# First recurrence step: earlier next-step messages for tiles 0–4, spread over two PSUM banks

A Trainium2 kernel in raw Bass, reviewed for correctness before it was run.

## The reference

~~~python
import numpy as np
import jax
import jax.numpy as jnp
def _softmax(x, axis=-1):
    return jax.nn.softmax(x, axis=axis)
def _gelu(x):
    return jax.nn.gelu(x, approximate=True)
def _silu(x):
    return jax.nn.silu(x)
def _sigmoid(x):
    return jax.nn.sigmoid(x)
def _layernorm(x, axis=-1, eps=1e-05):
    m = jnp.mean(x, axis=axis, keepdims=True)
    v = jnp.var(x, axis=axis, keepdims=True)
    return (x - m) / jnp.sqrt(v + eps)
def _scatter_add(tgt, idx, src, axis=0):
    return tgt.at[idx].add(src)
def _segment_sum(src, seg, n):
    return jax.ops.segment_sum(src, seg, n)
kernel_name = 'mk_gnn_preln_d1_gnn_r32_934935'
def setup_inputs(seed: int=0):
    np.random.seed(seed)
    _w = jnp.asarray
    def _rec_inputs():
        import jax
        import jax.numpy as jnp
        _gk = jax.random.key(seed)
        x = -0.0003713 + 1 * jax.random.normal(jax.random.fold_in(_gk, 1), (3125, 128), jnp.float32)
        _s = jax.random.randint(jax.random.fold_in(_gk, 2), (50000,), 0, 3125, jnp.int32)
        _d = jax.random.randint(jax.random.fold_in(_gk, 3), (50000,), 0, 3125, jnp.int32)
        _loop = jnp.arange(3125, dtype=jnp.int32)
        src = jnp.concatenate([_s, _d, _loop])
        dst = jnp.concatenate([_d, _s, _loop])
        _o = jnp.argsort(dst, stable=True)
        src = src[_o]
        dst = dst[_o]
        return (x, src, dst)
    x, src, dst = _rec_inputs()
    def _L0_gnn_setup():
        import jax, jax.numpy as jnp
        import numpy as np
        N_NODES = 3125
        N_EDGES = 18750
        H = 128
        NUM_STEPS = 5
        key = jax.random.key(seed)
        ks = jax.random.split(key, 8)
        s = 0.05
        return {'x': jax.random.normal(ks[0], (N_NODES, H), dtype=jnp.float32), 'edge_index': jax.random.randint(ks[1], (2, N_EDGES), 0, N_NODES, dtype=jnp.int64), 'W_msg': jax.random.normal(ks[2], (H, H), dtype=jnp.float32) * s, 'b_msg': jax.random.normal(ks[3], (H,), dtype=jnp.float32) * s, 'W_ih': jax.random.normal(ks[4], (3 * H, H), dtype=jnp.float32) * s, 'W_hh': jax.random.normal(ks[5], (3 * H, H), dtype=jnp.float32) * s, 'b_ih': jax.random.normal(ks[6], (3 * H,), dtype=jnp.float32) * s, 'b_hh': jax.random.normal(ks[7], (3 * H,), dtype=jnp.float32) * s}
    _L0_gnn_all = _L0_gnn_setup()
    _L0_gnn_in = {k: v for k, v in _L0_gnn_all.items() if k in ('W_msg', 'b_msg', 'W_ih', 'W_hh', 'b_ih', 'b_hh')}
    del _L0_gnn_all
    return {'x': x, 'src': src, 'dst': dst, 'L0_gnn_W_msg': _L0_gnn_in['W_msg'], 'L0_gnn_b_msg': _L0_gnn_in['b_msg'], 'L0_gnn_W_ih': _L0_gnn_in['W_ih'], 'L0_gnn_W_hh': _L0_gnn_in['W_hh'], 'L0_gnn_b_ih': _L0_gnn_in['b_ih'], 'L0_gnn_b_hh': _L0_gnn_in['b_hh']}
def reference(x, src, dst, L0_gnn_W_msg, L0_gnn_b_msg, L0_gnn_W_ih, L0_gnn_W_hh, L0_gnn_b_ih, L0_gnn_b_hh):
    import jax
    import jax.numpy as jnp
    def _L0_gnn_ref(x, edge_index, W_msg, b_msg, W_ih, W_hh, b_ih, b_hh):
        import jax, jax.numpy as jnp
        import numpy as np
        N_NODES = 3125
        N_EDGES = 18750
        H = 128
        NUM_STEPS = 5
        num_nodes = x.shape[0]
        row, col = (edge_index[0], edge_index[1])
        def step(h, _):
            messages = h[col] @ W_msg.T + b_msg
            agg = jax.ops.segment_sum(messages, row, num_segments=num_nodes)
            gi = agg @ W_ih.T + b_ih
            gh = h @ W_hh.T + b_hh
            i_r, i_z, i_n = jnp.split(gi, 3, axis=-1)
            h_r, h_z, h_n = jnp.split(gh, 3, axis=-1)
            r = jax.nn.sigmoid(i_r + h_r)
            z = jax.nn.sigmoid(i_z + h_z)
            n = jnp.tanh(i_n + r * h_n)
            h_new = (1.0 - z) * n + z * h
            return (h_new, None)
        h, _ = jax.lax.scan(step, x, None, length=NUM_STEPS)
        return h
    edge_index = jnp.stack([src, dst])
    h = jnp.maximum(_layernorm(x, axis=-1), 0.0)
    x = x + _L0_gnn_ref(h, edge_index, L0_gnn_W_msg, L0_gnn_b_msg, L0_gnn_W_ih, L0_gnn_W_hh, L0_gnn_b_ih, L0_gnn_b_hh)
    return x
_drawn_inputs = setup_inputs
def setup_inputs(seed=0):
    import zlib
    import numpy as np
    out = dict(_drawn_inputs(seed))
    spreads = {}
    factors = {}
    for name, (base, spread) in spreads.items():
        noise = np.random.default_rng([zlib.crc32(name.encode()), seed]).standard_normal(out[name].shape)
        drawn = base * np.exp(spread * noise) if base else spread * noise
        out[name] = jnp.asarray(drawn.astype(out[name].dtype))
    for name, factor in factors.items():
        out[name] = (out[name] * factor).astype(out[name].dtype)
    return out
~~~

## The kernel before

This version passed the check below.

Parts that the change does not touch are left out, as marked.

~~~python
import concourse.bass as bass
from concourse import mybir
from contextlib import ExitStack
def gnn_gated_recurrent_kernel(nc, x, src, dst, W_msg, b_msg, W_ih, W_hh, b_ih, b_hh, out):
    f32, f16, i32 = mybir.dt.float32, mybir.dt.float16, mybir.dt.int32
    ALU, ACT, AX = mybir.AluOpType, mybir.ActivationFunctionType, mybir.AxisListType
    N, H = x.shape
    E = src.shape[0]
    STEPS = 5
    P = 128
    NCH = (N + P - 1) // P
    LASTP = N - (NCH - 1) * P
    TW = 512
    NT = (N + TW - 1) // TW
    TQ = TW // P
    RS = N + 1
    WIDTH = [min(TW, N - TW * j) for j in range(NT)]
    CHUNKS = [[(k, min(P, N - P * k)) for k in range(TQ * j, min(TQ * j + TQ, NCH))] for j in range(NT)]
    BLK = 5
    NB = N // BLK
    RH = 25
    RL = N // RH
    SW, LW = 128, RL + 1
    CAP = 256
    NS = CAP // P
    BG = 125
    NG = NB // BG
    SEG = 256
    NSMP = E // SEG
    BATCH = 4
    GRP = 25
    NGRP = NB // GRP
    SIZES = [BATCH] * (GRP // BATCH) + [GRP % BATCH]
    BPG = len(SIZES)
    SLOT = [b % 4 for b in range(BPG)]
    PRIOR = [3, 3, 3, 7, 4, 4, 4]
    HI_AFTER = [2 * j + 1 for j in range(NT)]
    assert TQ == 4 and HI_AFTER[-1] < 2 * BPG and 4 * BPG >= NCH
    LATE = 3
    LAG = LATE + 1
    EARLY = 4
    DIV_MUL, DIV_SHIFT = 4195, 19
    assert N == NB * BLK == RH * RL and NB == NG * BG and BLK * RH == 125
    assert all((r * DIV_MUL) >> DIV_SHIFT == r // RL for r in range(N)) and N * DIV_MUL < 2 ** 24
    ET = E // 125
    UN = 3
    assert NGRP % 2 == 1 and (NCH - LATE) % 2 == 0
    assert ET * 125 == E and ET % UN == 0 and STEPS % 2 == 1
    adj_dram = nc.dram_tensor("adj_scratch", [N, N], f16).ap()
    counts_dram = adj_dram.rearrange("(b c) (h l) -> (c h) b l", c=BLK, l=RL)
    msg_dram = nc.dram_tensor("msg_scratch", [N, H], f32).ap()
    with ExitStack() as ctx:
        def sb(name, shape, dt):
            return ctx.enter_context(nc.sbuf_tensor(name, shape, dt))
        def sem(name):
            return ctx.enter_context(nc.semaphore(name))
# ... lines 57 to 87 left out
        bnst = carve(NCH * 6).rearrange("p (k s) -> p k s", s=6)
        bnmv = carve(NCH * 2).rearrange("p (k s) -> p k s", s=2)
        lnve, lnsd, lnrs, lnnm = (carve(NCH) for _ in range(4))
        smp_i = carve(NSMP, i32)
        smp_f = carve(NSMP)
        junk = carve(SEG * 2)
        seg_i = carve(NG * SEG, i32).rearrange("p (g e) -> p g e", g=NG)
        seg_f = carve(NG * SEG).rearrange("p (g e) -> p g e", g=NG)
        dst_i = carve(NG * CAP, i32).rearrange("p (g e) -> p g e", g=NG)
        src_i = carve(NG * CAP, i32).rearrange("p (g e) -> p g e", g=NG)
        cl_f = carve(NG * CAP).rearrange("p (g e) -> p g e", g=NG)
        rm_i = carve(NG * CAP, i32).rearrange("p (g e) -> p g e", g=NG)
        rh_i = carve(NG * CAP, i32).rearrange("p (g e) -> p g e", g=NG)
        sk_f = carve(NG * CAP).rearrange("p (g e) -> p g e", g=NG)
        sc_f = carve(NG * CAP).rearrange("p (g e) -> p g e", g=NG)
        lk_f = carve(NG * CAP).rearrange("p (g e) -> p g e", g=NG)
        blk_i = carve(NG, i32)
        off_i = carve(NG, i32)
        start_i = carve(NG, i32)
        blk_f, cnt_a, off_f, cnt_b, start_f = (small[:, 5 * i:5 * i + 5] for i in range(5))
        nlow, nhigh, ndiff, onecol, nval = (small[:, 25 + 5 * i:30 + 5 * i] for i in range(5))
        assert take[0] < (NCH - LATE) * RS // 2
        keys = work[:, :, :].rearrange("p a b -> p (a b)").bitcast(f16)
        skey = keys[:, 0:NB * NS * 2]
        lkey = keys[:, NB * NS * 2:2 * NB * NS * 2]
        OHN = BATCH * NS
        oh_mem = [adj[:, (NCH - LATE) * RS + i * OHN * (SW + LW):] for i in range(4)]
        ohS = [m[:, 0:OHN * SW].rearrange("p (t j) -> p t j", t=OHN) for m in oh_mem]
        ohL = [m[:, OHN * SW:OHN * (SW + LW)].rearrange("p (t j) -> p t j", t=OHN) for m in oh_mem]
        assert 4 * OHN * (SW + LW) <= LATE * RS and 2 * GRP * RL <= NCH * 2 * H
        stage = msgs[:, NCH * 2 * H:NCH * 2 * H + 2 * GRP * RL]
        g_iota = early[:, 0:N]
        g_one = early[:, N:2 * N]
        g_dst = early[:, 2 * N:2 * N + ET].bitcast(i32)
        g_srci = early[:, 2 * N + ET:2 * N + 2 * ET].bitcast(i32)
        g_src = early[:, 2 * N + 2 * ET:2 * N + 3 * ET]
        g_msg = early[:, 7 * ET + 2 * N:7 * ET + 2 * N + H]
        g_agg = early[:, 8 * ET + 2 * N:8 * ET + 3 * N]
        g_node = early[:, 8 * ET + 3 * N:8 * ET + 3 * N + NCH * H]
        ps = ctx.enter_context(nc.psum_tensor("ps", [P, 8, TW], f32))
        psAgg = [ps[:, 0, :], ps[:, 1, :]]
        psR, psZ, psI, psH, psM = (ps[:, i, :] for i in range(2, 7))
        psX = ps[:, 7, :]
        blkps = [ps[:, 2 + i, :].rearrange("p (b j) -> p b j", j=P) for i in range(4)]
        FIRST = [EARLY] + list(range(EARLY)) + list(range(EARLY + 1, NT))
        acc0 = {j: ps[:, bank, :] for j, bank in enumerate((0, 1, 7, 6, 3, 0, 1))}
        assert EARLY == 4 and NT == 7
        init_bank = [(0, 1, 6)[j % 3] for j in range(NT)]
        g_psA = [ps[:, i, :] for i in range(NT)]
        consts = sem("consts")
        x_padded = sem("x_padded")
        x_loaded = sem("x_loaded")
        w_loaded = sem("w_loaded")
        b_loaded = sem("b_loaded")
        smp_loaded = sem("smp_loaded")
        smp_conv = sem("smp_conv")
        smp_spread = sem("smp_spread")
        coarse_off = sem("coarse_off")
        seg_loaded = sem("seg_loaded")
        fine_off = sem("fine_off")
        win_loaded = [sem(f"win_loaded{g}") for g in range(NG)]
        dv = sem("dv")
        ln_var = sem("ln_var")
        ln_sd = sem("ln_sd")
        ln_scale = sem("ln_scale")
        x_normed = sem("x_normed")
        xT_ready = sem("xT_ready")
        h0_ready = sem("h0_ready")
        wT_ready = sem("wT_ready")
        wT_copied = sem("wT_copied")
        wm_scaled = sem("wm_scaled")
        b_split = sem("b_split")
        dv_msg_pad = sem("dv_msg_pad")
        keys_ready = sem("keys_ready")
        keyT_ready = sem("keyT_ready")
        skey_copied = sem("skey_copied")
        lkey_copied = sem("lkey_copied")
        chunk_summed = sem("chunk_summed")
        msgs_moved = sem("msgs_moved")
        nval_ready = sem("nval_ready")
        nval_summed = sem("nval_summed")
        flag_ready = sem("flag_ready")
        onehots_ready = sem("onehots_ready")
        blocks_done = sem("blocks_done")
        counts_staged = sem("counts_staged")
        stage_written = [sem("stage_written_even"), sem("stage_written_odd")]
        adj_loaded = sem("adj_loaded")
        late_loaded = [sem(f"late_loaded{i}") for i in range(LATE)]
        last_cleared = sem("last_cleared")
        agg_done = sem("agg_done")
        aggT_ready = sem("aggT_ready")
        r_summed = sem("r_summed")
        z_summed = sem("z_summed")
        n_summed = sem("n_summed")
        r_ready = sem("r_ready")
# ... lines 183 to 187 left out
        z_times = sem("z_times")
        h_ready = sem("h_ready")
        msg_done = sem("msg_done")
        msg_hi = sem("msg_hi")
        msg_lo = sem("msg_lo")
        x_again = sem("x_again")
        outT_done = sem("outT_done")
# ... lines 195 to 215 left out
        def _(sp):
# ... lines 217 to 242 left out
            with sp.If(fast):
# ... lines 244 to 248 left out
                for j in range(NT):
                    sp.wait_ge(out_added, j + 1)
                    k0, n = CHUNKS[j][0][0], len(CHUNKS[j])
                    if WIDTH[j] == TW:
                        sp.dma_start(out[TW * j:TW * (j + 1), :].rearrange("(k p) f -> p k f", p=P),
# ... lines 254 to 257 left out
            with sp.Else():
# ... lines 259 to 270 left out
                sp.wait_ge(agg_done, past(STEPS * NT))
                sp.wait_ge(h_ready, past(STEPS * NT))
                sp.dma_start(node[:, 0:NCH - 1, :], x[0:(NCH - 1) * P, :].rearrange("(k p) f -> p k f", p=P)
                             ).then_inc(x_again, 16)
# ... lines 275 to 345 left out
        def _(v):
            for started in (n_arg, h_ready, g_node_ready):
                v.sem_inc(started, 1)
            chain = [0]
# ... lines 350 to 405 left out
            nc.vector.memset(msgs[:, mpart(0, NCH - 1, 0):mpart(0, NCH - 1, 2)], 0.0).then_inc(dv_msg_pad, 1)
            def lo_part(m, par, j, bank=6):
                v.wait_ge(msg_hi, m + 1)
                rows, n, k0 = CHUNKS[j][-1][1], len(CHUNKS[j]), CHUNKS[j][0][0]
                tile = msgs[0:rows, mpart(par, k0, 0):mpart(par, k0 + n, 0)].rearrange("p (k a f) -> p k a f", a=2, f=H)
                nc.vector.tensor_tensor(tile[:, :, 1, :], ps[0:rows, bank, 0:n * H].rearrange("p (k f) -> p k f", f=H),
                                        tile[:, :, 0, :], ALU.subtract).then_inc(msg_lo, 1)
            def edge_keys(g):
                v.wait_ge(win_loaded[g], 32)
# ... lines 415 to 456 left out
            def lo_after(i):
                if i - 2 in HI_AFTER:
                    j = HI_AFTER.index(i - 2)
                    lo_part(j, 0, j, init_bank[j])
            for b in range(BPG):
                onehots(b, b * OHN * 2, b - 3 if b >= 4 else None)
                lo_after(b)
            for b in range(BPG):
                onehots(b, GRP * NS * 2 + b * OHN * 2, BPG + b - PRIOR[b] + 1)
                lo_after(BPG + b)
            lo_after(2 * BPG + 1)
            v.wait_ge(nval_summed, 1)
            nc.vector.tensor_scalar(flag[0:1, 0:1], psX[0:1, 0:1], float(E), None, ALU.is_equal).then_inc(flag_ready, 1)
            with v.Fori(2, NGRP) as g:
                for b in range(BPG):
                    onehots(b, g * (GRP * NS * 2) + b * OHN * 2, g * BPG + (b - PRIOR[b] + 1))
            v.wait_ge(flag_ready, 1)
            fast = v.value_load(flag[0:1, 0:1], min_val=0, max_val=1)
            def gates(g, cols, w):
                v.wait_ge(r_ready, past(g + 1))
                v.wait_ge(n_summed, g + 1)
                v.wait_ge(n_ready, past(g))
                nc.vector.scalar_tensor_tensor(out=tS[:, 0:w], in0=psH[:, 0:w], scalar=bcol[:, 5:6], in1=rS[:, 0:w],
                                               op0=ALU.add, op1=ALU.mult).then_inc(gated, 1)
                v.wait_ge(gated, g + 1)
                nc.vector.tensor_tensor(tS[:, 0:w], psI[:, 0:w], tS[:, 0:w], ALU.add).then_inc(n_arg, 1)
                v.wait_ge(n_ready, past(g + 1))
                h = hT[:, cols:cols + w]
                nc.vector.tensor_tensor(rS[:, 0:w], h, nS[:, 0:w], ALU.subtract).then_inc(h_minus_n, 1)
                v.wait_ge(h_minus_n, g + 1)
                v.wait_ge(z_ready, past(g + 1))
                nc.vector.tensor_tensor(rS[:, 0:w], rS[:, 0:w], zS[:, 0:w], ALU.mult).then_inc(z_times, 1)
                v.wait_ge(z_times, g + 1)
                nc.vector.tensor_tensor(h, rS[:, 0:w], nS[:, 0:w], ALU.add).then_inc(h_ready, 1)
            with v.If(fast):
                v.wait_ge(blocks_done, NGRP * BPG)
                nc.vector.memset(adj[:, (NCH - 1) * RS:NCH * RS], 0.0).then_inc(last_cleared, 1)
                v.wait_ge(stage_written[0], 32 * (NGRP // 2 + 1))
                v.wait_ge(stage_written[1], 32 * (NGRP // 2))
                def move_messages(s):
                    v.wait_ge(agg_done, past(NT * (s + 1)))
                    v.wait_ge(msg_lo, NT * (s + 1) + EARLY)
                    nc.vector.tensor_copy(msgs[:, mpart(0, 0, 0):mpart(0, TQ * EARLY, 0)],
                                          msgs[:, mpart(1, 0, 0):mpart(1, TQ * EARLY, 0)]).then_inc(msgs_moved, 1)
                def first_step():
                    for g in range(EARLY + 1):
                        gates(g, TW * FIRST[g], TW)
                    lo_part(NT, 1, 0)
                    lo_part(NT + 1, 1, 1)
                    gates(NT - 2, TW * (NT - 2), TW)
                    lo_part(NT + 2, 1, 2)
                    lo_part(NT + 3, 1, 3)
                    move_messages(0)
                    lo_part(NT + 4, 0, 4)
                    gates(NT - 1, TW * (NT - 1), WIDTH[NT - 1])
                def step(s, last):
                    g0 = s * NT
                    lo_part(g0 + NT - 2, 0, NT - 2)
                    lo_part(g0 + NT - 1, 0, NT - 1)
                    for j in range(NT):
                        gates(g0 + j, TW * j, WIDTH[j])
                        if last:
                            if j >= 1:
                                add_x(j - 1)
                        elif 1 <= j <= EARLY:
                            lo_part(g0 + NT + j - 1, 1, j - 1)
                            if j == EARLY:
                                move_messages(s)
                        elif j == NT - 2:
                            lo_part(g0 + NT + j - 1, 0, j - 1)
                    if last:
                        add_x(NT - 1)
                xres = msgs[:, mpart(1, 0, 0):].bitcast(f32).rearrange("p (k f) -> p k f", f=H)
                def add_x(j):
                    v.wait_ge(outT_done, j + 1)
                    if j == 0:
                        v.wait_ge(x_again, 32)
                    rows, n, k0 = CHUNKS[j][-1][1], len(CHUNKS[j]), CHUNKS[j][0][0]
                    nc.vector.tensor_tensor(xres[0:rows, k0:k0 + n, :],
                                            psM[0:rows, 0:n * H].rearrange("p (k f) -> p k f", f=H),
                                            xres[0:rows, k0:k0 + n, :], ALU.add).then_inc(out_added, 1)
                first_step()
                with v.Fori(1, STEPS - 1) as s:
                    step(s, False)
                step(STEPS - 1, True)
            with v.Else():
                v.wait_ge(g_edges, 32)
                nc.vector.tensor_copy(g_src[0:125, :], g_srci[0:125, :]).then_inc(g_conv, 1)
                v.wait_ge(g_conv, 1)
                v.wait_ge(g_consts, 1)
                node = g_node.rearrange("p (k f) -> p k f", f=H)
                with v.Fori(0, STEPS) as s:
                    for j in range(NT):
                        rows, n, k0 = CHUNKS[j][-1][1], len(CHUNKS[j]), CHUNKS[j][0][0]
                        v.wait_ge(g_node_sum, s * NT + j + 1)
                        v.wait_ge(agg_done, past(NT * s))
                        nc.vector.tensor_copy(node[0:rows, k0:k0 + n, :],
                                              psM[0:rows, 0:n * H].rearrange("p (k f) -> p k f", f=H)
                                              ).then_inc(g_node_ready, 1)
                    with v.Fori(0, ET) as t:
                        v.wait_ge(g_tile_done, past(s * ET + t))
# ... lines 558 to 567 left out
                for j in range(NT):
                    rows, n, k0 = CHUNKS[j][-1][1], len(CHUNKS[j]), CHUNKS[j][0][0]
                    v.wait_ge(outT_done, j + 1)
                    nc.vector.tensor_tensor(node[0:rows, k0:k0 + n, :],
# ... lines 572 to 574 left out
        def _(act):
# ... lines 576 to 589 left out
            nc.scalar.activation(bm2[:, :], ps[0:2, 1, 3 * P:4 * P], ACT.Copy).then_inc(wT_copied, 1)
            def hi_part(m, par, j, bank=6):
                act.wait_ge(msg_done, m + 1)
                rows, n, k0 = CHUNKS[j][-1][1], len(CHUNKS[j]), CHUNKS[j][0][0]
                tile = msgs[0:rows, mpart(par, k0, 0):mpart(par, k0 + n, 0)].rearrange("p (k a f) -> p k a f", a=2, f=H)
                nc.scalar.activation(tile[:, :, 0, :], ps[0:rows, bank, 0:n * H].rearrange("p (k f) -> p k f", f=H),
                                     ACT.Copy).then_inc(msg_hi, 1)
            def copy_lkey(g):
                act.wait_ge(keyT_ready, g + 1)
# ... lines 599 to 607 left out
                                     ).then_inc(h0_ready, 1)
            for g in range(2, NG):
                copy_lkey(g)
            act.wait_ge(dv_msg_pad, 1)
            def stage_batch(b, par, ready, free=None):
                act.wait_ge(blocks_done, ready)
                if b == 0 and free is not None:
                    act.wait_ge(stage_written[par], free)
                col = (par * GRP + b * BATCH) * RL
                nc.scalar.activation(stage[0:125, col:col + SIZES[b] * RL].rearrange("p (b j) -> p b j", j=RL),
                                     blkps[SLOT[b]][0:125, 0:SIZES[b], 0:RL], ACT.Copy).then_inc(counts_staged, 1)
            for g in range(2):
                for b in range(BPG):
                    stage_batch(b, g, g * BPG + b + 1)
                    if g * BPG + b in HI_AFTER:
                        j = HI_AFTER.index(g * BPG + b)
                        hi_part(j, 0, j, init_bank[j])
            for b in range(BPG):
                stage_batch(b, 0, 2 * BPG + b + 1, 32)
            with act.Fori(3, NGRP - 1, 2) as g:
                for b in range(BPG):
                    stage_batch(b, 1, g * BPG + b + 1, 16 * (g - 1))
                for b in range(BPG):
                    stage_batch(b, 0, g * BPG + BPG + b + 1, 16 * (g + 1))
            act.wait_ge(flag_ready, 1)
            fast = act.value_load(flag[0:1, 0:1], min_val=0, max_val=1)
            def gates(g, w):
                act.wait_ge(r_summed, g + 1)
                act.wait_ge(h_ready, past(g))
                nc.scalar.activation(rS[:, 0:w], psR[:, 0:w], ACT.Sigmoid, bias=brz[:, 0:1]).then_inc(r_ready, 1)
                act.wait_ge(z_summed, past(g + 1))
                nc.scalar.activation(zS[:, 0:w], psZ[:, 0:w], ACT.Sigmoid, bias=brz[:, 1:2]).then_inc(z_ready, 1)
                act.wait_ge(n_arg, past(g + 1))
                nc.scalar.activation(nS[:, 0:w], tS[:, 0:w], ACT.Tanh, bias=bcol[:, 2:3]).then_inc(n_ready, 1)
            with act.If(fast):
                def evac(g, w, bank):
                    act.wait_ge(agg_done, past(g + 1))
                    act.wait_ge(z_summed, past(g))
                    nc.scalar.activation(aggT[:, 0:w], bank[:, 0:w], ACT.Identity, scale=invs
                                         ).then_inc(aggT_ready, 1)
                act.wait_ge(stage_written[0], 32 * (NGRP // 2 + 1))
                act.wait_ge(stage_written[1], 32 * (NGRP // 2))
                def first_step():
                    evac(0, TW, acc0[FIRST[0]])
                    for g in range(EARLY + 1):
                        evac(g + 1, TW, acc0[FIRST[g + 1]])
                        gates(g, TW)
                    hi_part(NT, 1, 0)
                    hi_part(NT + 1, 1, 1)
                    evac(NT - 1, WIDTH[NT - 1], acc0[NT - 1])
                    gates(NT - 2, TW)
                    hi_part(NT + 2, 1, 2)
                    hi_part(NT + 3, 1, 3)
                    hi_part(NT + 4, 0, 4)
                    gates(NT - 1, WIDTH[NT - 1])
                def step(s, last):
                    g0 = s * NT
                    hi_part(g0 + NT - 2, 0, NT - 2)
                    hi_part(g0 + NT - 1, 0, NT - 1)
                    evac(g0, TW, psAgg[0])
                    for j in range(NT):
                        if j < NT - 1:
                            evac(g0 + j + 1, WIDTH[j + 1], psAgg[(j + 1) % 2])
                        gates(g0 + j, WIDTH[j])
                        if not last and 1 <= j < NT - 1:
                            hi_part(g0 + NT + j - 1, 1 if j <= EARLY else 0, j - 1)
                first_step()
                with act.Fori(1, STEPS - 1) as s:
                    step(s, False)
                step(STEPS - 1, True)
            with act.Else():
                with act.Fori(0, STEPS) as s:
                    for j in range(NT):
                        gates(s * NT + j, WIDTH[j])
        @block.tensor
        def _(pe):
            for started in (z_summed, agg_done, g_tile_done):
                pe.sem_inc(started, 1)
            pe.wait_ge(smp_conv, 1)
            pe.wait_ge(consts, 6)
            nc.tensor.matmul(psX[0:BG, 0:NSMP], ones[0:1, 0:BG], smp_f[0:1, :], start=True, stop=True
                             ).then_inc(smp_spread, 1)
            pe.wait_ge(wm_scaled, 1)
            for i in range(7):
                nc.tensor.transpose(ps[:, i // 4, (i % 4) * P:(i % 4 + 1) * P], wnat[:, i, :], ident[:, :])
            pe.wait_ge(b_split, 1)
            nc.tensor.matmul(ps[0:2, 1, 3 * P:4 * P], bhl[:, :], ident[:, :], start=True, stop=True
                             ).then_inc(wT_ready, 1)
            def node_product(chunks, bank=6):
                for k, rows in chunks:
                    to = ps[0:rows, bank, (k % TQ) * H:(k % TQ + 1) * H]
                    nc.tensor.matmul(to, hT[:, P * k:P * k + rows], WmT[:, :], start=True, stop=False)
                    last = nc.tensor.matmul(to, ones2[0:2, 0:rows], bm2[0:2, :], start=False, stop=True)
                return last
            def edge_key_transposes(g):
                pe.wait_ge(keys_ready, g + 1)
                if g >= 1:
                    pe.wait_ge(skey_copied, g)
                    pe.wait_ge(lkey_copied, g)
                for bank, key in ((4, sc_f), (5, lk_f)):
                    for t in range(NS):
# ... lines 709 to 713 left out
            for j in range(NT):
                pe.wait_ge(x_normed, CHUNKS[j][-1][0] + 1)
                if j >= 2:
                    pe.wait_ge(h0_ready, j - 1)
                for k, rows in CHUNKS[j]:
                    last = nc.tensor.transpose(ps[:, 2 + j % 2, (k % TQ) * P:(k % TQ) * P + rows], xs[0:rows, k, :],
                                               ident[0:rows, 0:rows])
# ... lines 721 to 747 left out
            def first_messages(g):
                def beside(b):
                    i = g * BPG + b
                    j = i // 2
                    if i % 2 == 0 and j >= 3:
                        pe.wait_ge(msg_lo, j - 2)
                    two = [c for c in CHUNKS[j] if c[0] in (2 * i, 2 * i + 1)]
                    if two:
                        last = node_product(two, init_bank[j])
                        if two[-1] == CHUNKS[j][-1]:
                            last.then_inc(msg_done, 1)
                return beside
            EARLY_SUMS = [(part, j) for part in range(2) for j in range(EARLY)]
# ... lines 761 to 767 left out
            def early_sums(k, start=False):
                def beside(b):
                    if b == 0:
                        pe.wait_ge(adj_loaded, 16 * k + 16)
                    sum_chunk(k, EARLY_SUMS[b:b + 1] if b < BPG - 1 else EARLY_SUMS[b:], start)
                return beside
            count_group(0, first_messages(0))
            count_group(1, first_messages(1))
            with pe.Fori(2, LAG) as g:
                count_group(g)
            pe.wait_ge(flag_ready, 1)
            pe.wait_ge(msg_lo, NT)
            count_group(LAG, early_sums(0, start=True))
            with pe.Fori(LAG + 1, NGRP) as g:
                count_group(g, early_sums(g - LAG))
            pe.wait_ge(counts_staged, NGRP * BPG)
            for k in range(NGRP - LAG):
                for part in range(2):
                    nc.tensor.matmul(acc0[EARLY], msgs[:, mpart(0, k, part):mpart(0, k, part) + H],
                                     adj[:, k * RS + TW * EARLY:k * RS + TW * (EARLY + 1)],
                                     start=(k == 0 and part == 0), stop=False, skip_group_check=True)
            for k in range(NGRP - LAG, NCH - LATE):
                pe.wait_ge(adj_loaded, 16 * (k + 1))
                sum_chunk(k, EARLY_SUMS)
            fast = pe.value_load(flag[0:1, 0:1], min_val=0, max_val=1)
            def gru_products(g, j, src_agg):
                w = WIDTH[j]
                h = hT[:, TW * j:TW * j + w]
                pe.wait_ge(r_ready, past(g))
                nc.tensor.matmul(psR[:, 0:w], WhhT[:, 0, :], h, start=True, stop=False)
                nc.tensor.matmul(psR[:, 0:w], WihT[:, 0, :], src_agg, start=False, stop=True).then_inc(r_summed, 1)
                pe.wait_ge(n_arg, past(g))
                nc.tensor.matmul(psH[:, 0:w], WhhT[:, 2, :], h, start=True, stop=True)
                nc.tensor.matmul(psI[:, 0:w], WihT[:, 2, :], src_agg, start=True, stop=True).then_inc(n_summed, 1)
                pe.wait_ge(z_ready, past(g))
                nc.tensor.matmul(psZ[:, 0:w], WhhT[:, 1, :], h, start=True, stop=False)
                nc.tensor.matmul(psZ[:, 0:w], WihT[:, 1, :], src_agg, start=False, stop=True).then_inc(z_summed, 1)
            def out_transpose(j):
                for k, rows in CHUNKS[j]:
                    last = nc.tensor.transpose(psM[0:rows, (k % TQ) * H:(k % TQ + 1) * H], hT[:, P * k:P * k + rows],
                                               ident[:, :])
                last.then_inc(outT_done, 1)
            with pe.If(fast):
                def messages(m, j):
                    pe.wait_ge(msg_hi, m)
                    pe.wait_ge(msg_lo, m)
                    node_product(CHUNKS[j]).then_inc(msg_done, 1)
                def aggregate(j, k0, k1, waits={}, bank=None):
                    w = WIDTH[j]
                    bank = psAgg[j % 2] if bank is None else bank
                    for k in range(k0, k1):
                        if k in waits:
                            pe.wait_ge(msg_lo, waits[k])
                        for part in range(2):
                            last = nc.tensor.matmul(bank[:, 0:w], msgs[:, mpart(0, k, part):mpart(0, k, part) + H],
                                                    adj[:, k * RS + TW * j:k * RS + TW * j + w],
                                                    start=(k == 0 and part == 0), stop=(k == NCH - 1 and part == 1))
                    if k1 == NCH:
                        last.then_inc(agg_done, 1)
                def gru(g, j):
                    pe.wait_ge(aggT_ready, past(g + 1))
                    gru_products(g, j, aggT[:, 0:WIDTH[j]])
                def first_step():
                    def complete(j, k0=NCH - LATE):
                        for k in range(k0, NCH):
                            if j == FIRST[0] and k >= NCH - LATE:
                                pe.wait_ge(late_loaded[k - NCH], 16)
                            for part in range(2):
                                last = nc.tensor.matmul(acc0[j], msgs[:, mpart(0, k, part):mpart(0, k, part) + H],
                                                        adj[:, k * RS + TW * j:k * RS + TW * (j + 1)], start=False,
                                                        stop=(k == NCH - 1 and part == 1), skip_group_check=True)
                        last.then_inc(agg_done, 1)
                    complete(FIRST[0], NGRP - LAG)
                    complete(FIRST[1])
                    gru(0, FIRST[0])
                    for j in FIRST[2:EARLY + 1]:
                        complete(j)
                    t5 = NT - 2
                    gru(1, FIRST[1])
                    aggregate(t5, 0, 8, bank=acc0[t5])
                    gru(2, FIRST[2])
                    aggregate(t5, 8, 16, bank=acc0[t5])
                    gru(3, FIRST[3])
                    aggregate(t5, 16, NCH, bank=acc0[t5])
                    gru(4, FIRST[4])
                    aggregate(NT - 1, 0, NCH, bank=acc0[NT - 1])
                    pe.wait_ge(h_ready, past(3))
                    messages(NT, 0)
                    messages(NT + 1, 1)
                    gru(5, t5)
                    pe.wait_ge(h_ready, past(5))
                    messages(NT + 2, 2)
                    messages(NT + 3, 3)
                    messages(NT + 4, 4)
                def step(s, last):
                    g0 = s * NT
                    waits = {TQ * j: g0 + j + 1 for j in range(EARLY, NT)}
                    pe.wait_ge(aggT_ready, past(g0))
                    pe.wait_ge(msgs_moved, s)
                    aggregate(0, 0, 6, waits)
                    gru(g0 - 1, NT - 1)
                    aggregate(0, 6, 14, waits)
                    pe.wait_ge(h_ready, past(g0 - 1))
                    messages(g0 + NT - 2, NT - 2)
                    aggregate(0, 14, 18, waits)
                    pe.wait_ge(h_ready, past(g0))
                    messages(g0 + NT - 1, NT - 1)
                    aggregate(0, 18, NCH, waits)
                    for j in range(NT):
                        if j < NT - 1:
                            if j >= 1:
                                pe.wait_ge(aggT_ready, past(g0 + j))
                            aggregate(j + 1, 0, NCH)
                        if last or j < NT - 1:
                            gru(g0 + j, j)
                        if 1 <= j < NT - 1:
                            pe.wait_ge(h_ready, past(g0 + j))
                            if last:
                                if j >= 2:
                                    pe.wait_ge(out_added, j - 1)
                                out_transpose(j - 1)
                            else:
                                messages(g0 + NT + j - 1, j - 1)
                first_step()
                with pe.Fori(1, STEPS - 1) as s:
                    step(s, False)
                step(STEPS - 1, True)
                for j in range(NT - 2, NT):
                    pe.wait_ge(h_ready, past(NT * (STEPS - 1) + j + 1))
                    pe.wait_ge(out_added, j)
                    out_transpose(j)
            with pe.Else():
                with pe.Fori(0, STEPS) as s:
                    pe.wait_ge(h_ready, past(s * NT))
                    for j in range(NT):
                        pe.wait_ge(g_node_ready, past(s * NT + j))
                        node_product(CHUNKS[j]).then_inc(g_node_sum, 1)
                    pe.wait_ge(g_node_ready, past(s * NT + NT))
                    def edges(u, i, first=False, final=False):
                        pe.wait_ge(g_gathered[i], s * (16 * ET // UN) + 16 * u + 16)
                        pe.wait_ge(g_onehot, s * ET + u * UN + (i + 1))
# ... lines 909 to 925 left out
                    for j in range(NT):
                        gru_products(s * NT + j, j, g_agg[:, TW * j:TW * j + WIDTH[j]])
                pe.wait_ge(h_ready, past(STEPS * NT))
                for j in range(NT):
                    if j >= 1:
                        pe.wait_ge(out_added, j)
                    out_transpose(j)
_INS = ['x', 'src', 'dst', 'L0_gnn_W_msg', 'L0_gnn_b_msg', 'L0_gnn_W_ih', 'L0_gnn_W_hh', 'L0_gnn_b_ih', 'L0_gnn_b_hh']
_OUTS = [((3125, 128), 'float32')]
def kernel(**inputs):
# ... lines 936 to 941 left out
    for name in _INS:
        a = _np.ascontiguousarray(inputs[name])
        arrays[f"in_{name}_dram"] = a
        args.append(nc.dram_tensor(f"in_{name}_dram", a.shape, _mybir.dt.from_np(a.dtype), kind="ExternalInput").ap())
    for i, (shape, dtype) in enumerate(_OUTS):
        dt = _mybir.dt.from_np(_np.dtype(dtype))
        args.append(nc.dram_tensor(f"out_{i}_dram", shape, dt, kind="ExternalOutput").ap())
# ... lines 949 to 953 left out
~~~

## The change

The change starts the next step's message products earlier in the first GRU step. It alternates them between PSUM banks 7 and 6, which are free once the early aggregates held there have been copied out. With two banks the tensor engine can form one tile's messages while the scalar and vector engines still split the previous tile's into high and low halves. The move of the double-buffered messages also comes earlier, ahead of tile 5's gates.

~~~diff
--- before.py
+++ after.py
@@ -131,8 +131,9 @@
         blkps = [ps[:, 2 + i, :].rearrange("p (b j) -> p b j", j=P) for i in range(4)]
         FIRST = [EARLY] + list(range(EARLY)) + list(range(EARLY + 1, NT))
         acc0 = {j: ps[:, bank, :] for j, bank in enumerate((0, 1, 7, 6, 3, 0, 1))}
         assert EARLY == 4 and NT == 7
+        next_bank = (7, 6, 7, 6, 7)
         init_bank = [(0, 1, 6)[j % 3] for j in range(NT)]
         g_psA = [ps[:, i, :] for i in range(NT)]
         consts = sem("consts")
         x_padded = sem("x_padded")
@@ -500,15 +501,15 @@
                                           msgs[:, mpart(1, 0, 0):mpart(1, TQ * EARLY, 0)]).then_inc(msgs_moved, 1)
                 def first_step():
                     for g in range(EARLY + 1):
                         gates(g, TW * FIRST[g], TW)
-                    lo_part(NT, 1, 0)
-                    lo_part(NT + 1, 1, 1)
+                        if g == EARLY - 1:
+                            lo_part(NT, 1, 0, next_bank[0])
+                    for j in range(1, EARLY):
+                        lo_part(NT + j, 1, j, next_bank[j])
+                    move_messages(0)
                     gates(NT - 2, TW * (NT - 2), TW)
-                    lo_part(NT + 2, 1, 2)
-                    lo_part(NT + 3, 1, 3)
-                    move_messages(0)
-                    lo_part(NT + 4, 0, 4)
+                    lo_part(NT + EARLY, 0, EARLY, next_bank[EARLY])
                     gates(NT - 1, TW * (NT - 1), WIDTH[NT - 1])
                 def step(s, last):
                     g0 = s * NT
                     lo_part(g0 + NT - 2, 0, NT - 2)
@@ -651,15 +652,15 @@
                     evac(0, TW, acc0[FIRST[0]])
                     for g in range(EARLY + 1):
                         evac(g + 1, TW, acc0[FIRST[g + 1]])
                         gates(g, TW)
-                    hi_part(NT, 1, 0)
-                    hi_part(NT + 1, 1, 1)
+                        if g == EARLY - 1:
+                            hi_part(NT, 1, 0, next_bank[0])
+                    for j in range(1, EARLY):
+                        hi_part(NT + j, 1, j, next_bank[j])
                     evac(NT - 1, WIDTH[NT - 1], acc0[NT - 1])
                     gates(NT - 2, TW)
-                    hi_part(NT + 2, 1, 2)
-                    hi_part(NT + 3, 1, 3)
-                    hi_part(NT + 4, 0, 4)
+                    hi_part(NT + EARLY, 0, EARLY, next_bank[EARLY])
                     gates(NT - 1, WIDTH[NT - 1])
                 def step(s, last):
                     g0 = s * NT
                     hi_part(g0 + NT - 2, 0, NT - 2)
@@ -811,8 +812,13 @@
                 def messages(m, j):
                     pe.wait_ge(msg_hi, m)
                     pe.wait_ge(msg_lo, m)
                     node_product(CHUNKS[j]).then_inc(msg_done, 1)
+                def next_messages(j):
+                    if j >= 2:
+                        pe.wait_ge(msg_hi, NT + j - 1)
+                        pe.wait_ge(msg_lo, NT + j - 1)
+                    node_product(CHUNKS[j], next_bank[j]).then_inc(msg_done, 1)
                 def aggregate(j, k0, k1, waits={}, bank=None):
                     w = WIDTH[j]
                     bank = psAgg[j % 2] if bank is None else bank
                     for k in range(k0, k1):
@@ -848,18 +854,20 @@
                     gru(2, FIRST[2])
                     aggregate(t5, 8, 16, bank=acc0[t5])
                     gru(3, FIRST[3])
                     aggregate(t5, 16, NCH, bank=acc0[t5])
+                    pe.wait_ge(h_ready, past(2))
+                    next_messages(0)
                     gru(4, FIRST[4])
+                    pe.wait_ge(h_ready, past(3))
+                    next_messages(1)
                     aggregate(NT - 1, 0, NCH, bank=acc0[NT - 1])
-                    pe.wait_ge(h_ready, past(3))
-                    messages(NT, 0)
-                    messages(NT + 1, 1)
+                    pe.wait_ge(h_ready, past(4))
+                    next_messages(2)
+                    pe.wait_ge(h_ready, past(5))
+                    next_messages(3)
                     gru(5, t5)
-                    pe.wait_ge(h_ready, past(5))
-                    messages(NT + 2, 2)
-                    messages(NT + 3, 3)
-                    messages(NT + 4, 4)
+                    next_messages(4)
                 def step(s, last):
                     g0 = s * NT
                     waits = {TQ * j: g0 + j + 1 for j in range(EARLY, NT)}
                     pe.wait_ge(aggT_ready, past(g0))
~~~

## The check

The check is the build for the chip, then a run in the instruction-level simulator with its race detector on. The run must end, and the outputs must be finite and agree with the reference within bounds. The ways it can end:

A. it passes
B. a data race: two accesses to the same memory (SBUF, PSUM or DRAM) that nothing orders, a PSUM bank conflict among them
C. a semaphore race: a wait that different increments can meet, or an increment or clear that is not ordered with a wait and can change what the wait sees
D. deadlock or hang: instructions wait on each other for ever, whether the build finds the cycle, the simulator stops, or the run times out
E. NaN or inf turns up in an output or on the way
F. wrong values: finite, but they differ from the reference by more than the check allows
G. a read of memory that was never written or still holds another tile's data, or an access out of bounds
H. the build refuses the kernel: no space, an operand or instruction that the hardware rules do not allow, or a check of the builder such as low-precision accumulation
I. the chip stops the program with an error

## The review, before the run

Constants: NT = 7, NCH = 25, EARLY = 4, `FIRST = [4,0,1,2,3,5,6]`. First-step banks for tiles 0–6 are 0, 1, 7, 6, 3, 0, 1. `past(n)` is taken as n + 1, matching the one starting increment on `h_ready`, `n_arg`, `z_summed` and `agg_done`.

**Banks 7 and 6, first reuse.** This is the most exposed place, because `next_messages(0)` and `(1)` wait on neither `msg_hi` nor `msg_lo`.
- Bank 7 held tile 2's sum, which ACT reads in `evac(3)`. PE passes `gru(3, FIRST[3])`, which waits `aggT_ready` at `past(4)`, before message 0.
- Bank 6 held tile 3's sum, which ACT reads in `evac(4)`. `gru(4, FIRST[4])` waits `past(5)` before message 1.
- Both accumulation groups were closed by `complete`. The flag read of bank 7 precedes the early sums through `flag_ready`.

**Later reuse.** Tile j reuses the bank of tile j−2. Waiting for `NT + j - 1` on both semaphores means tiles 0..j−2 are split.
- Tile 2 waits for 8, tile 3 for 9 and tile 4 for 10.
- `lo_part` waits for `msg_hi`, so ACT and DVE never read one message at once.
- ACT cannot reach the next message in that bank until PE has seen `msg_lo`, so there is no bank collision.
- Step 1's `messages(12, 5)` in bank 6 waits for 12 on both.

**hT.** Tile j (0..3) is gate index j+1, so it needs j+2 finished gates. The waits are `past(2)`, `past(3)`, `past(4)` and `past(5)` for tiles 0 to 3. Tile 4 is gate 0 and finished long before. No product reads an old state.

**msgs.** Message 0's halves can now be written while `aggregate(NT - 1, ...)` still reads.
- They go to parity 1 and the aggregate reads `mpart(0, ...)`. These are separate halves, since `stage` occupies parity 1 from `NCH * 2 * H`.
- Staging DMAs out of parity 1 are finished: ACT and DVE both wait on `stage_written`.
- Tile 4 writes parity 0. Its `msg_done` value of 12 follows all seven aggregates on PE.
- `move_messages(0)` waits for `agg_done` at `past(7)` and `msg_lo` at 11. All four preceding `lo_part` calls give exactly 11, each after its `msg_hi`. PE waits for `msgs_moved` 1 before step 1.

**Deadlock, traced by engine.**
- PE: aggregate 5, m0, gru 4, m1, aggregate 6, m2, m3, gru 5, m4.
- ACT: evac 4, gates 3, hi 0, evac 5, gates 4, hi 1–3, evac 6, gates 5, hi 4, gates 6.
- DVE: gates 3, lo 0, gates 4, lo 1–3, move, gates 5, lo 4, gates 6.
- hi 0 needs m0, which needs only gates 1 and PE work through gru 3. evac 5 needs gru 4, which needs evac 4 and gates 3.
- m2 needs lo 0, which follows gates 3. m3 needs gates 4 and lo 1; lo 1 needs m1, which is already issued.
- gru 5 needs evac 5 and gates 4. evac 6 needs gru 5, which needs no hi or lo beyond tile 1.
- The move needs aggregate 6 and lo 3, both before gates 5. m4 needs lo 2.
- gru 6 runs in step 1 and needs evac 6, which ACT performs before gates 5. There is no cycle.

**Counts.** The first step still adds five to each of `msg_done`, `msg_hi` and `msg_lo`, reaching 12. Step 1's `waits` (12, 13, 14) and `hi_part(g0 + NT - 2, ...)` still line up. Each semaphore keeps a single incrementing engine after its start value. PE running two messages ahead of ACT is harmless with a `>=` wait and separate banks.

**PSUM accumulation.** `node_product` clears a bank's written-bits per 128-column chunk. It closes each chunk before opening the next, and no open group shares bank 6 or 7.

**aggT, rS, zS, tS, nS.** Gate and evacuation order is unchanged, and the guards (`z_summed`, `h_ready`, `n_ready`) are untouched.

**Shapes and numerics.** The helpers already take a `bank` argument. Tiles 0–4 are full, with four 128-row chunks, so reads cover only written columns. The arithmetic is the same.

The place that deserves the least trust is the unguarded first write of banks 7 and 6. The `aggT_ready` waits inside `gru` close it.

A 92%, B 3%, C 1%, D 2%, E 0%, F 1%, G 0.5%, H 0.5%, I 0%.

Forecast: A

## The result

The version passed the check.

## Which parts matter

Each of these was run through the same check:

- the change without its part at lines 852 to 861 (from `gru(4, FIRST[4])`) of the kernel before: gave wrong values ("output 0 (3125, 128): relative error 6.510e-01 (under 2e-2 is asked for); farthest at (970, 101): 2.3680191040039062 for 6.686000823974609")

## Why

The version passed the build, the race detector and the comparison. The argument below takes `past(n)` as n plus one starting increment; its definition is in a part left out.

**The three engines agree on the bank.** The tensor engine writes `node_product(CHUNKS[j], next_bank[j])`. The scalar engine splits with `hi_part(NT + j, 1, j, next_bank[j])`, and the vector engine uses `lo_part` with the same entry. Tiles 0 to 4 therefore use banks 7, 6, 7, 6, 7 on all three.

The left-out run decides this point as a whole. Without the part at lines 852 to 861 it gave wrong values, with a relative error of 6.510e-01 against the 2e-2 asked for. The range is read here as the whole new tensor-engine schedule, so that the old `messages` calls return.

Those calls write the default `bank=6`. The split of tiles 0, 2 and 4 then reads bank 7, which last held tile 2's aggregate. The counts still add up to 12 and the splits still follow `msg_done`, so the run ends with finite, wrong numbers. The farthest element, row 970, does not locate the cause, since messages mix nodes in every later step.

**First write of banks 7 and 6.** `next_messages` has no split wait for j = 0 or 1.
- Bank 7 held tile 2's aggregate, read by `evac(3)`. `gru(3, FIRST[3])` waits for `aggT_ready` at `past(4)` and stands before message 0.
- Bank 6 held tile 3's aggregate, read by `evac(4)`. `gru(4, FIRST[4])` waits for `past(5)` and stands before message 1.

Moving message 1 above `gru(4, FIRST[4])` would lose the second order and let a matmul write bank 6 while `evac(4)` may read it (not run).

**Second and third writes.** `pe.wait_ge(msg_hi, NT + j - 1)` and its `msg_lo` twin ask for 8, 9 and 10 before tiles 2, 3 and 4. After the initial seven, 8 means that tile 0 is split, 9 tile 1 and 10 tile 2, each the previous user of the bank. The `h_ready` waits do not replace them: `lo_part` of tile 0 comes after `gates` 3 on the vector engine, so `past(4)` says nothing about it. Asking `msg_lo` for one less would allow an overwrite during a split (not run).

**New state.** `FIRST` puts tile 4 at gate 0 and tiles 0 to 3 at gates 1 to 4. The waits `past(2)` to `past(5)` before messages 0 to 3 each cover the gate that rewrites that slice of `hT`. They are not the only order. The `r_ready` waits inside `gru(3, FIRST[3])` and `gru(4, FIRST[4])` come from sigmoids that the scalar engine starts only after `h_ready` at `past(2)` and `past(3)`, which covers messages 0 and 1. The `msg_lo` waits of messages 2 and 3 count splits that stand behind gates 3 and 4 in the vector engine's queue. Lowering one `h_ready` wait by one need therefore not fail (not run).

**Message halves.** Tiles 0 to 3 go to parity 1, while `aggregate(NT - 1, ...)` reads parity 0. Tile 4 goes to parity 0, but its `msg_done` of 12 comes after that aggregate in the tensor engine's order. `move_messages(0)` waits for all seven `agg_done` increments and for `msg_lo` 11, which the four preceding `lo_part` calls reach.

**No cycle.** The scalar engine runs `gates` 4 before the splits of tiles 1 to 3. Message 3 waits for `h_ready` at `past(5)`, which needs that gate. If the split loop stood above `gates(EARLY, TW)`, the scalar engine would wait at tile 3's split for message 3, the tensor engine would wait for gate 4 on the vector engine, and gate 4 would wait for a sigmoid queued behind that split (not run).

The runs do not settle whether each new wait is needed by itself, nor whether the new order is faster.

## On a chip

The pass shows no time saved, and it ran no chip. The Trainium skill's page "PSUM — Partial Sum Buffer" says the chip neither arbitrates nor stalls when two engines meet in one bank and quadrant, so a chip run depends on the semaphore order argued from the code for banks 6 and 7.

## The review in hindsight

The forecast was right. The deciding step was closing the unguarded writes: "PE passes `gru(3, FIRST[3])`, which waits `aggT_ready` at `past(4)`, before message 0", with the matching line for bank 6. The counts of 8, 9 and 10 for reuse and the engine-by-engine trace closed the race and the deadlock.

One point got less attention than the left-out run shows it deserves. The review says "The helpers already take a `bank` argument" but never states that writer and both readers take the same `next_bank` entry for each tile. That agreement is visible in the changed lines. When the tensor-engine schedule is taken back alone, the counts still fit and only the values are wrong.

## What to carry to other kernels

When a change moves a producer's output to alternating banks, list for each tile the bank that the writer and every reader uses, besides the semaphore counts. In the run without the tensor-engine part the program still ended, and only the comparison caught the mismatch. For each reuse of a bank, name its last reader and the wait that covers it; the first use in a new role may be covered by a wait inside a helper called earlier.
